# Rework of the last two chunks: a separate schedule for the final chunk on three engines, its pair products sent through DRAM in two half-chunk runs, and products issued before transposes in the second half of the chunk before it

A Trainium2 kernel in raw Bass, reviewed for correctness before it was run.

## The reference

~~~python
import numpy as np
import jax
import jax.numpy as jnp
def _softmax(x, axis=-1):
    return jax.nn.softmax(x, axis=axis)
def _gelu(x):
    return jax.nn.gelu(x, approximate=True)
def _silu(x):
    return jax.nn.silu(x)
def _sigmoid(x):
    return jax.nn.sigmoid(x)
def _layernorm(x, axis=-1, eps=1e-05):
    m = jnp.mean(x, axis=axis, keepdims=True)
    v = jnp.var(x, axis=axis, keepdims=True)
    return (x - m) / jnp.sqrt(v + eps)
def _scatter_add(tgt, idx, src, axis=0):
    return tgt.at[idx].add(src)
def _segment_sum(src, seg, n):
    return jax.ops.segment_sum(src, seg, n)
kernel_name = 'mk_dlrm_tower_d1_rec_r8_7bd7f4'
def setup_inputs(seed: int=0):
    np.random.seed(seed)
    _w = jnp.asarray
    def _rec_inputs():
        import jax
        import jax.numpy as jnp
        _tk = jax.random.key(seed)
        ids = jnp.stack([jax.random.randint(jax.random.fold_in(_tk, 200 + f), (2048,), 0, v, jnp.int32) for f, v in enumerate([125000, 12500, 12500, 12500, 12500, 1000, 12500, 12500, 12500, 1000, 12500, 1000, 1000, 1250, 1250, 12500, 1000, 1250, 1000, 1250, 1000, 1000, 1000, 1000, 1000, 1000])], axis=1)
        tbl_0 = 0.05 * jax.random.normal(jax.random.fold_in(_tk, 500 + 0), (125000, 128), jnp.float32)
        tbl_1 = 0.05 * jax.random.normal(jax.random.fold_in(_tk, 500 + 1), (12500, 128), jnp.float32)
        tbl_2 = 0.05 * jax.random.normal(jax.random.fold_in(_tk, 500 + 2), (12500, 128), jnp.float32)
        tbl_3 = 0.05 * jax.random.normal(jax.random.fold_in(_tk, 500 + 3), (12500, 128), jnp.float32)
        tbl_4 = 0.05 * jax.random.normal(jax.random.fold_in(_tk, 500 + 4), (12500, 128), jnp.float32)
        tbl_5 = 0.05 * jax.random.normal(jax.random.fold_in(_tk, 500 + 5), (1000, 128), jnp.float32)
        tbl_6 = 0.05 * jax.random.normal(jax.random.fold_in(_tk, 500 + 6), (12500, 128), jnp.float32)
        tbl_7 = 0.05 * jax.random.normal(jax.random.fold_in(_tk, 500 + 7), (12500, 128), jnp.float32)
        tbl_8 = 0.05 * jax.random.normal(jax.random.fold_in(_tk, 500 + 8), (12500, 128), jnp.float32)
        tbl_9 = 0.05 * jax.random.normal(jax.random.fold_in(_tk, 500 + 9), (1000, 128), jnp.float32)
        tbl_10 = 0.05 * jax.random.normal(jax.random.fold_in(_tk, 500 + 10), (12500, 128), jnp.float32)
        tbl_11 = 0.05 * jax.random.normal(jax.random.fold_in(_tk, 500 + 11), (1000, 128), jnp.float32)
        tbl_12 = 0.05 * jax.random.normal(jax.random.fold_in(_tk, 500 + 12), (1000, 128), jnp.float32)
        tbl_13 = 0.05 * jax.random.normal(jax.random.fold_in(_tk, 500 + 13), (1250, 128), jnp.float32)
        tbl_14 = 0.05 * jax.random.normal(jax.random.fold_in(_tk, 500 + 14), (1250, 128), jnp.float32)
        tbl_15 = 0.05 * jax.random.normal(jax.random.fold_in(_tk, 500 + 15), (12500, 128), jnp.float32)
        tbl_16 = 0.05 * jax.random.normal(jax.random.fold_in(_tk, 500 + 16), (1000, 128), jnp.float32)
        tbl_17 = 0.05 * jax.random.normal(jax.random.fold_in(_tk, 500 + 17), (1250, 128), jnp.float32)
        tbl_18 = 0.05 * jax.random.normal(jax.random.fold_in(_tk, 500 + 18), (1000, 128), jnp.float32)
        tbl_19 = 0.05 * jax.random.normal(jax.random.fold_in(_tk, 500 + 19), (1250, 128), jnp.float32)
        tbl_20 = 0.05 * jax.random.normal(jax.random.fold_in(_tk, 500 + 20), (1000, 128), jnp.float32)
        tbl_21 = 0.05 * jax.random.normal(jax.random.fold_in(_tk, 500 + 21), (1000, 128), jnp.float32)
        tbl_22 = 0.05 * jax.random.normal(jax.random.fold_in(_tk, 500 + 22), (1000, 128), jnp.float32)
        tbl_23 = 0.05 * jax.random.normal(jax.random.fold_in(_tk, 500 + 23), (1000, 128), jnp.float32)
        tbl_24 = 0.05 * jax.random.normal(jax.random.fold_in(_tk, 500 + 24), (1000, 128), jnp.float32)
        tbl_25 = 0.05 * jax.random.normal(jax.random.fold_in(_tk, 500 + 25), (1000, 128), jnp.float32)
        _rk = jax.random.fold_in(_tk, 7)
        r_dense_features = -0.000520686 + 1.00062 * jax.random.normal(jax.random.fold_in(_rk, 101), (2048, 128), jnp.float32)
        W_top1 = 0.0405887 * jax.random.normal(jax.random.fold_in(_tk, 801), (607, 512), jnp.float32)
        W_top2 = 0.0441942 * jax.random.normal(jax.random.fold_in(_tk, 802), (512, 256), jnp.float32)
        W_top3 = 0.0625 * jax.random.normal(jax.random.fold_in(_tk, 803), (256, 1), jnp.float32)
        b_top1 = jnp.zeros((512,), jnp.float32)
        b_top2 = jnp.zeros((256,), jnp.float32)
        return (r_dense_features, ids, tbl_0, tbl_1, tbl_2, tbl_3, tbl_4, tbl_5, tbl_6, tbl_7, tbl_8, tbl_9, tbl_10, tbl_11, tbl_12, tbl_13, tbl_14, tbl_15, tbl_16, tbl_17, tbl_18, tbl_19, tbl_20, tbl_21, tbl_22, tbl_23, tbl_24, tbl_25, W_top1, b_top1, W_top2, b_top2, W_top3)
    r_dense_features, ids, tbl_0, tbl_1, tbl_2, tbl_3, tbl_4, tbl_5, tbl_6, tbl_7, tbl_8, tbl_9, tbl_10, tbl_11, tbl_12, tbl_13, tbl_14, tbl_15, tbl_16, tbl_17, tbl_18, tbl_19, tbl_20, tbl_21, tbl_22, tbl_23, tbl_24, tbl_25, W_top1, b_top1, W_top2, b_top2, W_top3 = _rec_inputs()
    def _L0_rec_setup():
        import jax, jax.numpy as jnp
        import numpy as np
        B, F, D = (2048, 26, 128)
        key = jax.random.key(seed)
        k1, k2 = jax.random.split(key)
        dense_features = jax.random.normal(k1, (B, D), dtype=jnp.float32)
        sparse_values = jax.random.normal(k2, (B, F, D), dtype=jnp.float32)
        return {'dense_features': dense_features, 'sparse_values': sparse_values}
    _L0_rec_all = _L0_rec_setup()
    _L0_rec_in = {k: v for k, v in _L0_rec_all.items() if k in ()}
    del _L0_rec_all
    return {'r_dense_features': r_dense_features, 'ids': ids, 'tbl_0': tbl_0, 'tbl_1': tbl_1, 'tbl_2': tbl_2, 'tbl_3': tbl_3, 'tbl_4': tbl_4, 'tbl_5': tbl_5, 'tbl_6': tbl_6, 'tbl_7': tbl_7, 'tbl_8': tbl_8, 'tbl_9': tbl_9, 'tbl_10': tbl_10, 'tbl_11': tbl_11, 'tbl_12': tbl_12, 'tbl_13': tbl_13, 'tbl_14': tbl_14, 'tbl_15': tbl_15, 'tbl_16': tbl_16, 'tbl_17': tbl_17, 'tbl_18': tbl_18, 'tbl_19': tbl_19, 'tbl_20': tbl_20, 'tbl_21': tbl_21, 'tbl_22': tbl_22, 'tbl_23': tbl_23, 'tbl_24': tbl_24, 'tbl_25': tbl_25, 'W_top1': W_top1, 'b_top1': b_top1, 'W_top2': W_top2, 'b_top2': b_top2, 'W_top3': W_top3}
def reference(r_dense_features, ids, tbl_0, tbl_1, tbl_2, tbl_3, tbl_4, tbl_5, tbl_6, tbl_7, tbl_8, tbl_9, tbl_10, tbl_11, tbl_12, tbl_13, tbl_14, tbl_15, tbl_16, tbl_17, tbl_18, tbl_19, tbl_20, tbl_21, tbl_22, tbl_23, tbl_24, tbl_25, W_top1, b_top1, W_top2, b_top2, W_top3):
    import jax
    import jax.numpy as jnp
    def _L0_rec_ref(dense_features, sparse_values):
        import jax, jax.numpy as jnp
        import numpy as np
        B, F, D = (2048, 26, 128)
        sd = jnp.einsum('bfd,bd->bf', sparse_values, dense_features)
        ss = jnp.einsum('bfd,bgd->bfg', sparse_values, sparse_values)
        iu, ju = jnp.triu_indices(F, k=1)
        pairs = ss[:, iu, ju]
        return jnp.concatenate([dense_features, sd, pairs], axis=1)
    e = jnp.stack([tbl_0[ids[:, 0]], tbl_1[ids[:, 1]], tbl_2[ids[:, 2]], tbl_3[ids[:, 3]], tbl_4[ids[:, 4]], tbl_5[ids[:, 5]], tbl_6[ids[:, 6]], tbl_7[ids[:, 7]], tbl_8[ids[:, 8]], tbl_9[ids[:, 9]], tbl_10[ids[:, 10]], tbl_11[ids[:, 11]], tbl_12[ids[:, 12]], tbl_13[ids[:, 13]], tbl_14[ids[:, 14]], tbl_15[ids[:, 15]], tbl_16[ids[:, 16]], tbl_17[ids[:, 17]], tbl_18[ids[:, 18]], tbl_19[ids[:, 19]], tbl_20[ids[:, 20]], tbl_21[ids[:, 21]], tbl_22[ids[:, 22]], tbl_23[ids[:, 23]], tbl_24[ids[:, 24]], tbl_25[ids[:, 25]]], axis=1)
    z = _L0_rec_ref(r_dense_features, e)
    z = z.reshape(z.shape[0], -1)
    h = jnp.concatenate([z, r_dense_features], axis=1)
    h = jnp.maximum(h @ W_top1 + b_top1, 0.0)
    h = jnp.maximum(h @ W_top2 + b_top2, 0.0)
    y = h @ W_top3
    return y
_drawn_inputs = setup_inputs
def setup_inputs(seed=0):
    import zlib
    import numpy as np
    out = dict(_drawn_inputs(seed))
    spreads = {'b_top1': (0.0, 0.1), 'b_top2': (0.0, 0.1)}
    factors = {}
    for name, (base, spread) in spreads.items():
        noise = np.random.default_rng([zlib.crc32(name.encode()), seed]).standard_normal(out[name].shape)
        drawn = base * np.exp(spread * noise) if base else spread * noise
        out[name] = jnp.asarray(drawn.astype(out[name].dtype))
    for name, factor in factors.items():
        out[name] = (out[name] * factor).astype(out[name].dtype)
    return out
~~~

## The kernel before

This version passed the check below.

~~~python
import concourse.bass as bass
from concourse import mybir
from contextlib import ExitStack
FEATURES = 26
SMALL_ROWS = 1000
SMALL = 7
def vector_order(table_rows):
    small = [f for f in range(FEATURES) if table_rows[f] == SMALL_ROWS][:SMALL]
    return [f for f in range(FEATURES) if f not in small] + [FEATURES] + small
def pair_blocks():
    n, half = FEATURES, FEATURES // 2
    return [[(4 * t + 1, 4, n + 1, n),
             [(half, 1, n + 1, half), (half + half * (n + 1), 1, n + 1, half), (n * (n + 1) - half, 1, 1, half)][t]]
            for t in range(3)]
def pair_tiles():
    return [[divmod(first + d + step * i, FEATURES) for first, sequences, step, length in blocks
             for d in range(sequences) for i in range(length)] for blocks in pair_blocks()]
def dlrm_tower(nc: bass.Bass, dense, ids, small_ids, tables, w_pairs, w_top1, b_top1, w_top2, b_top2, w_top3, out):
    fp32, fp32r, i32 = mybir.dt.float32, mybir.dt.float32r, mybir.dt.int32
    ALU = mybir.AluOpType
    ACT = mybir.ActivationFunctionType
    B, D = dense.shape
    ORDER = vector_order([t.shape[0] for t in tables])
    V = len(ORDER)
    W = V - 1
    GATHERED = ORDER[:ORDER.index(FEATURES)]
    G = len(GATHERED)
    SMALLS = ORDER[G + 1:]
    P = 128
    CHUNK = 256
    NCHUNK = B // CHUNK
    Q = CHUNK // P
    S = 4
    PARTS = [(0, 0, 32), (1, 0, 64), (2, 32, 64), (2, 64, 96), (3, 64, S * V)]
    GROUPS = CHUNK // S
    SUBGROUPS = P // S
    BATCH = 8
    BATCHES = SUBGROUPS // BATCH
    KP = 125
    KS = SMALL_ROWS // KP
    HALF = KS // 2
    TILES = pair_tiles()
    KT, KR = len(TILES), len(TILES[0])
    H1 = w_top1.shape[1]
    H2 = w_top2.shape[1]
    J1, J2 = H1 // P, H2 // P
    TGROUPS = [list(range(v, min(v + 4, G + 1))) for v in range(0, G + 1, 4)]
    NT = len(TGROUPS)
    NPAIRS = (SMALL + 1) // 2
    FIRST_SMALLS = SMALL - SMALL // 2
    QUARTERS = [[0], [1], [2], list(range(3, NT))]
    T_PLACE, PAIR_PLACE, HALF_FILLS = [], [], 0
    for h, ts in enumerate(QUARTERS):
        if h % 2 == 1:
            PAIR_PLACE.append(HALF_FILLS)
            HALF_FILLS += 1
        for t in ts:
            T_PLACE.append(HALF_FILLS)
            HALF_FILLS += 1
    MLP_FILLS = 4
    START_T = [[t for t in (2 * pair, 2 * pair + 1) if t < NT] for pair in range(NPAIRS)]
    START_PAIR = [pair + sum(len(ts) for ts in START_T[:pair]) for pair in range(NPAIRS)]
    def t_fill(m, q, t):
        if isinstance(m, int) and m == 0 and q == 0:
            return START_PAIR[t // 2] + 1 + t % 2
        alone = isinstance(m, int) and m == NCHUNK - 1 and q == 1
        return NPAIRS + NT + HALF_FILLS * (Q * m + q - 1) + (t if alone else T_PLACE[t])
    def looked_up(q, h):
        i = BATCHES * q + h
        return i if SMALL == Q * BATCHES or i < SMALL - 1 else {Q * BATCHES - 1: SMALL - 1}.get(i)
    def small_fill(m, pair):
        if isinstance(m, int) and m == 0:
            return START_PAIR[pair]
        return NPAIRS + NT + HALF_FILLS * (Q * (m - 1) + pair // 2) + PAIR_PLACE[pair % 2]
    def standing(m, u):
        return m if isinstance(m, int) else 2 + u
    def following(m, u, q):
        if q + 1 < Q:
            return m, u, q + 1
        return None if isinstance(m, int) and m == NCHUNK - 1 else (m + 1, 1 - u, 0)
    products = nc.dram_tensor("products", (NCHUNK, V * W, S, GROUPS), fp32, kind="Internal").ap()
    ctx = ExitStack()
    with ctx:
        def sb(name, shape, dt=fp32):
            return ctx.enter_context(nc.sbuf_tensor(name, shape, dt))
        def pb(name, shape):
            return ctx.enter_context(nc.psum_tensor(name, shape, fp32))
        def sem(name):
            return ctx.enter_context(nc.semaphore(name))
        SLOTS = 2 * Q
        index = sb("index", [P, SLOTS, FEATURES], i32)
        rows = [sb(f"rows{n}", [P, (G + 1) * D]) for n in range(Q)]
        vec = [sb(f"vec{u}", [D, CHUNK * V]) for u in range(2)]
        gram = [sb(f"gram{u}", [P, 2, W, GROUPS]) for u in range(2)]
        pairs = sb("pairs", [KR + 1, KT, CHUNK])
        table_hi = sb("table_hi", [KP, SMALL, KS * D], fp32r)
        table_lo = sb("table_lo", [KP, SMALL, KS * D], fp32r)
        wanted = sb("wanted", [P, SMALL, CHUNK], i32)
        row_of = sb("row_of", [P, KS])
        onehot = sb("onehot", [KP, 2, HALF, CHUNK], fp32r)
        ident = sb("ident", [P, P])
        w1p = sb("w1p", [KR + 1, KT, H1])
        w1d = sb("w1d", [D, H1])
        w2_hi = sb("w2_hi", [P, J1, H2], fp32r)
        w2_lo = sb("w2_lo", [P, J1, H2], fp32r)
        b2 = sb("b2", [P, J2])
        w3 = sb("w3", [P, J2])
        hid1_hi = sb("hid1_hi", [P, J1, CHUNK], fp32r)
        hid1_lo = sb("hid1_lo", [P, J1, CHUNK], fp32r)
        hid2 = sb("hid2", [P, J2, CHUNK])
        y = hid2[0:1, 0, :]
        STAGES = 4
        RAW = KS * D
        staged = [gram[n // 2][:, :, :, :].rearrange("p e v n -> p (e v n)")[:, n % 2 * RAW:(n % 2 + 1) * RAW]
                  for n in range(STAGES)]
        w2_raw = staged[(SMALL + 1) % STAGES].rearrange("p (t n) -> p t n", t=J1)
        w1a, w1b = staged[SMALL % STAGES][:, 0:H1], staged[SMALL % STAGES][:, H1:2 * H1]
        psT = [pb(f"psT{i}", [P, 512]) for i in range(2)]
        psG = [pb(f"psG{i}", [P, 2, 512]) for i in range(2)]
        psM = [pb(f"psM{i}", [P, 2, CHUNK]) for i in range(2)]
        ident_zero = sem("ident_zero")
        constants_ready = sem("constants_ready")
        w_loaded = sem("w_loaded")
        wd_ready = sem("wd_ready")
        w2_hi_ready = sem("w2_hi_ready")
        w2_ready = sem("w2_ready")
        ones_ready = sem("ones_ready")
        staged_ready = [sem(f"staged_ready{n}") for n in range(STAGES)]
        hi_ready = sem("hi_ready")
        lo_ready = sem("lo_ready")
        wanted_ready = [sem(f"wanted_ready{i}") for i in range(2)]
        onehot_ready = sem("onehot_ready")
        onehot_used = sem("onehot_used")
        wanted_started = sem("wanted_started")
        gathers_started = sem("gathers_started")
        index_ready = [sem(f"index_ready{n}") for n in range(SLOTS)]
        dense_ready = [sem(f"dense_ready{q}") for q in range(Q)]
        rows_ready = [[sem(f"rows_ready{q}_{t}") for t in range(NT)] for q in range(Q)]
        t_full = sem("t_full")
        t_copied = sem("t_copied")
        gram_full = [sem(f"gram_full{i}") for i in range(2)]
        gram_copied = [sem(f"gram_copied{i}") for i in range(2)]
        gram_stored = sem("gram_stored")
        pairs_ready = sem("pairs_ready")
        mlp_full = sem("mlp_full")
        mlp_copied = sem("mlp_copied")
        hid1_split = sem("hid1_split")
        y_stored = sem("y_stored")
        G_IN = BATCHES // 2
        STORES = S
        LOADS = 2 * KT
        block = ctx.enter_context(nc.Block())
        def over_chunks(eng, step):
            for u in range(2):
                step(u, u, u == 0, False)
            with eng.Fori(1, NCHUNK // 2 - 1) as c:
                for u in range(2):
                    step(2 * c + u, u, False, False)
            for u in range(2):
                step(NCHUNK - 2 + u, u, False, u == 1)
        @block.gpsimd
        def _(pool):
            def gather(m, u, q):
                n = Q * u + q
                pool.wait_ge(index_ready[n], 16 * (m // 2 + 1) if isinstance(m, int) else 16 * ((m - u) // 2 + 1))
                for t, vs in enumerate(TGROUPS):
                    if not (isinstance(m, int) and m == 0):
                        pool.wait_ge(t_full, t_fill(m - 1, q, t) + 1)
                    if not isinstance(m, int):
                        pool.sem_inc(gathers_started, 1)
                    for v in vs:
                        if v < G:
                            pool.indirect_dma_start(
                                out=rows[q][:, v * D:(v + 1) * D], out_offset=None, in_=tables[GATHERED[v]],
                                in_offset=bass.IndirectOffsetOnAxis(ap=index[:, n, GATHERED[v]:GATHERED[v] + 1], axis=0),
                            ).then_inc(rows_ready[q][t], 16)
            def step(m, u, first, last):
                for q in range(Q):
                    gather(m, u, q)
            pool.memset(ident[:, :], 0.0).then_inc(ident_zero, 1)
            pool.memset(pairs[:, 0, :], 1.0).then_inc(ones_ready, 1)
            pool.iota(row_of[:, :], pattern=[[1, KS]], base=0, channel_multiplier=KS,
                      allow_small_or_imprecise_dtypes=True).then_inc(constants_ready, 1)
            pool.wait_ge(ident_zero, 1)
            pool.affine_select(out=ident[:, :], in_=ident[:, :], compare_op=ALU.not_equal, fill=1.0,
                               base=0, pattern=[[-1, P]], channel_multiplier=1).then_inc(constants_ready, 1)
            over_chunks(pool, step)
        @block.sync
        def _(sp):
            def load_index(m, u, q):
                at = m * CHUNK + q * P
                sp.dma_start(index[:, Q * u + q, :], ids[bass.ds(at, P), :]).then_inc(index_ready[Q * u + q], 16)
            def load_dense(m, q):
                at = m * CHUNK + q * P
                sp.dma_start(rows[q][:, G * D:], dense[bass.ds(at, P), :]).then_inc(dense_ready[q], 16)
            def load_wanted(m, i):
                a, b = ((0, FIRST_SMALLS), (FIRST_SMALLS, SMALL))[i]
                part = small_ids[a:b, bass.ds(m * CHUNK, CHUNK)]
                sp.dma_start(wanted[:, a:b, :], part.unsqueeze(0).broadcast_to([P, b - a, CHUNK]))\
                  .then_inc(wanted_ready[i], 16)
            def load_table(i):
                to = staged[i % STAGES]
                if i >= STAGES:
                    sp.wait_ge(lo_ready, i - STAGES + 1)
                if i < SMALL:
                    table = tables[SMALLS[i]].rearrange("(p k) d -> p (k d)", k=KS)
                    for p, n in ((0, 112), (112, KP - 112)):
                        sp.dma_start(to[p:p + n, :], table[p:p + n, :]).then_inc(staged_ready[i % STAGES], 16)
                elif i == SMALL:
                    sp.dma_start(w1a, w_top1[0:D, :]).then_inc(staged_ready[i % STAGES], 16)
                    sp.dma_start(w1b, w_top1[w_top1.shape[0] - D:, :]).then_inc(staged_ready[i % STAGES], 16)
                else:
                    for t in range(0, J1, 2):
                        sp.dma_start(w2_raw[:, t:t + 2, :], w_top2.rearrange("(t p) n -> p t n", p=P)[:, t:t + 2, :])\
                          .then_inc(staged_ready[i % STAGES], 16)
            def step(m, u, first, last):
                if first:
                    sp.dma_start(w1p[0:KR, :, :], w_pairs.rearrange("(t r) n -> r t n", r=KR)).then_inc(w_loaded, 16)
                    sp.dma_start(w1p[KR:KR + 1, 0, :], b_top1.unsqueeze(0)).then_inc(w_loaded, 16)
                    sp.dma_start(b2[:, :], b_top2).then_inc(w_loaded, 16)
                    sp.dma_start(w3[:, :], w_top3).then_inc(w_loaded, 16)
                more = not (isinstance(m, int) and m >= NCHUNK - 2)
                for q in range(Q):
                    if not last:
                        sp.wait_ge(t_full, t_fill(m, q, NT - 1) + 1)
                        load_dense(m + 1, q)
                    if more:
                        load_index(m + 2, u, q)
                        sp.wait_ge(onehot_ready, 2 * SMALL * (m + 1) + 2 * (FIRST_SMALLS, SMALL)[q])
                        if not isinstance(m, int):
                            sp.sem_inc(wanted_started, 1)
                        load_wanted(m + 2, q)
                for i in range(2):
                    sp.wait_ge(gram_copied[i], Q * G_IN * (m + 1))
                for s in range(S):
                    sp.dma_start(products[m, :, s, :].rearrange("(a b) n -> a b n", b=W),
                                 gram[u][V * s:V * (s + 1), s % 2, :, :]).then_inc(gram_stored, 16)
                sp.wait_ge(gram_stored, 16 * STORES * (m + 1))
                if first:
                    sp.wait_ge(ones_ready, 1)
                else:
                    sp.wait_ge(mlp_full, MLP_FILLS * (m - 1) + 2)
                for t, blocks in enumerate(pair_blocks()):
                    r = 0
                    for start, sequences, row_step, n in blocks:
                        base = products[m, start:start + 1, :, :]
                        size = S * GROUPS
                        part = bass.AP(tensor=base.tensor, offset=base.offset,
                                       ap=[[size, sequences], [row_step * size, n], [1, size]])
                        sp.dma_start(pairs[r:r + sequences * n, t, :], part).then_inc(pairs_ready, 16)
                        r += sequences * n
            load_index(0, 0, 0)
            load_wanted(0, 0)
            for i in range(2):
                load_table(i)
            load_index(0, 0, 1)
            load_dense(0, 0)
            load_wanted(0, 1)
            for i in range(2, STAGES):
                load_table(i)
            load_dense(0, 1)
            for i in range(STAGES, SMALL + 2):
                load_table(i)
            for q in range(Q):
                load_index(1, 1, q)
            for i in range(2):
                sp.wait_ge(onehot_ready, 2 * (FIRST_SMALLS, SMALL)[i])
                load_wanted(1, i)
            over_chunks(sp, step)
        def copy_products(copy, u, q, h):
            at = q * SUBGROUPS + h * BATCH
            for s, p, end in PARTS:
                last = copy(gram[u][p:end, s % 2, :, at:at + BATCH].rearrange("a b (k n) -> a k n b", k=2),
                            psG[h % 2][p:end, :, 0:4 * S * W]
                            .rearrange("a k (n s b) -> a k n s b", n=4, s=S)[:, :, :, s, :])
            return last
        def places(u, q, v, n):
            return vec[u][:, q * P * V:(q + 1) * P * V].rearrange("d (b v) -> d v b", v=V)[:, v:v + n, :]
        @block.scalar
        def _(act):
            def copy(o, i):
                return act.activation(o, i, ACT.Copy)
            def copy_pair(m, u, pair):
                act.wait_ge(t_full, small_fill(m, pair) + 1)
                i = small_fill(standing(m, u), pair)
                n = min(2, SMALL - 2 * pair)
                for q in range(Q):
                    last = copy(places(u, q, G + 1 + 2 * pair, n),
                                psT[i % 2][:, 0:n * CHUNK].rearrange("d (v q b) -> d q v b", v=n, q=Q)[:, q, :, :])
                return last
            def copy_transposes(m, u, q, t):
                act.wait_ge(t_full, t_fill(m, q, t) + 1)
                vs = TGROUPS[t]
                return copy(places(u, q, vs[0], len(vs)),
                            psT[t_fill(standing(m, u), q, t) % 2][:, 0:len(vs) * P].rearrange("d (v b) -> d v b", b=P))
            def mlp(m, h):
                if h == 0 and isinstance(m, int) and m == 0:
                    act.wait_ge(w_loaded, 16 * 4)
                act.wait_ge(mlp_full, MLP_FILLS * m + h + 1)
                if h < 2:
                    act.activation(hid1_hi[:, 2 * h:2 * h + 2, :], psM[h][:, :, :], ACT.Relu).then_inc(mlp_copied, 1)
                if h == 2:
                    if not (isinstance(m, int) and m == 0):
                        act.wait_ge(y_stored, 16 * m)
                    act.activation(hid2[:, 0, :], psM[0][:, 0, :], ACT.Relu, bias=b2[:, 0:1])
                    act.activation(hid2[:, 1, :], psM[0][:, 1, :], ACT.Relu, bias=b2[:, 1:2]).then_inc(mlp_copied, 1)
                if h == 3:
                    act.activation(y.rearrange("o (n s) -> o s n", s=S),
                                   psM[1][0:1, 0, :].rearrange("o (s n) -> o s n", s=S), ACT.Copy).then_inc(mlp_copied, 1)
                    act.wait_ge(mlp_copied, MLP_FILLS * (m + 1))
                    act.dma_start(out[bass.ds(m * CHUNK, CHUNK), :].rearrange("b o -> o b"), y).then_inc(y_stored, 16)
            def step(m, u, first, last):
                for q in range(Q):
                    after = following(m, u, q)
                    for h in range(BATCHES):
                        if h % 2 == 1 and not last:
                            copy_pair(m + 1, 1 - u, q * NPAIRS // 2 + h // 2).then_inc(t_copied, 1)
                        if after:
                            for t in QUARTERS[h]:
                                copy_transposes(*after, t).then_inc(t_copied, 1)
                        if q == 1 and not first and not last:
                            mlp(m - 1, h)
                        if h % 2 == 1:
                            act.wait_ge(gram_full[1], G_IN * (Q * m + q) + h // 2 + 1)
                            if q == 0 and h == 1:
                                if isinstance(m, int) and m < 2:
                                    act.wait_ge(lo_ready, SMALL)
                                    act.wait_ge(wd_ready, 1)
                                    act.wait_ge(w2_ready, 1)
                                else:
                                    act.wait_ge(gram_stored, 16 * STORES * (m - 1))
                            copy_products(copy, u, q, h).then_inc(gram_copied[1], 1)
                if last:
                    for h in range(MLP_FILLS):
                        mlp(m - 1, h)
            def upper(i):
                act.wait_ge(staged_ready[i % STAGES], 32 * (i // STAGES + 1))
                copy(table_hi[:, i, :], staged[i % STAGES][0:KP, :]).then_inc(hi_ready, 1)
            for i in range(STAGES):
                upper(i)
            for pair in range(NPAIRS):
                copy_pair(0, 0, pair).then_inc(t_copied, 1)
                for t in START_T[pair]:
                    copy_transposes(0, 0, 0, t).then_inc(t_copied, 1)
                for i in range(STAGES + 2 * pair, min(STAGES + 2 * pair + 2, SMALL)):
                    upper(i)
            act.wait_ge(staged_ready[(SMALL + 1) % STAGES], 32 * ((SMALL + 1) // STAGES + 1))
            copy(w2_hi[:, :, :], w2_raw).then_inc(w2_hi_ready, 1)
            over_chunks(act, step)
            for h in range(MLP_FILLS):
                mlp(NCHUNK - 1, h)
            act.wait_ge(y_stored, 16 * NCHUNK)
        @block.vector
        def _(dve):
            def copy(o, i):
                return dve.tensor_copy(o, i)
            def split(i):
                dve.wait_ge(staged_ready[i % STAGES], 32 * (i // STAGES + 1))
                dve.wait_ge(hi_ready, i + 1)
                dve.tensor_tensor(table_lo[:, i, :], staged[i % STAGES][0:KP, :], table_hi[:, i, :].bitcast(fp32),
                                  ALU.subtract).then_inc(lo_ready, 1)
            def onehots(m, i):
                if i in (0, FIRST_SMALLS):
                    dve.wait_ge(wanted_ready[i // FIRST_SMALLS], 16 * (m + 1))
                used = (2 * SMALL - NPAIRS) * m + 3 * (i // 2)
                for half in range(2):
                    if not (isinstance(m, int) and m == 0 and i == 0):
                        if i % 2 == 1:
                            dve.wait_ge(onehot_used, used + 1 + half)
                        elif half == 0:
                            dve.wait_ge(onehot_used, used)
                        elif i == 0:
                            dve.wait_ge(t_full, small_fill(m - 1, NPAIRS - 1) + 1)
                        else:
                            dve.wait_ge(t_full, small_fill(m, i // 2 - 1) + 1)
                    for k in range(HALF):
                        o = half * HALF + k
                        last = dve.tensor_scalar(onehot[:, half, k, :], wanted[0:KP, i, :], row_of[0:KP, o:o + 1], None,
                                                 ALU.is_equal)
                    last.then_inc(onehot_ready, 1)
            dve.wait_ge(constants_ready, 2)
            onehots(0, 0)
            split(0)
            for i in range(1, SMALL):
                split(i)
                onehots(0, i)
            dve.wait_ge(staged_ready[SMALL % STAGES], 32 * (SMALL // STAGES + 1))
            dve.tensor_tensor(w1d[:, :], w1a, w1b, ALU.add).then_inc(wd_ready, 1)
            dve.wait_ge(w2_hi_ready, 1)
            dve.tensor_tensor(w2_lo[:, :, :], w2_raw, w2_hi[:, :, :].bitcast(fp32), ALU.subtract).then_inc(w2_ready, 1)
            def lower(m, h):
                dve.wait_ge(mlp_copied, MLP_FILLS * m + h + 1)
                dve.scalar_tensor_tensor(hid1_lo[:, 2 * h:2 * h + 2, :], psM[h][:, :, :], 0.0,
                                         hid1_hi[:, 2 * h:2 * h + 2, :].bitcast(fp32), ALU.max, ALU.subtract)\
                   .then_inc(hid1_split, 1)
            def step(m, u, first, last):
                for q in range(Q):
                    for h in range(0, BATCHES, 2):
                        for g in (h, h + 1):
                            if not last and looked_up(q, g) is not None:
                                onehots(m + 1, looked_up(q, g))
                            if q == 1 and g in (1, 2) and not first and not last:
                                lower(m - 1, g - 1)
                        dve.wait_ge(gram_full[0], G_IN * (Q * m + q) + h // 2 + 1)
                        if q == 0 and h == 0 and not (isinstance(m, int) and m < 2):
                            dve.wait_ge(gram_stored, 16 * STORES * (m - 1))
                        copy_products(copy, u, q, h).then_inc(gram_copied[0], 1)
            over_chunks(dve, step)
            for m in (NCHUNK - 2, NCHUNK - 1):
                for h in range(2):
                    lower(m, h)
        @block.tensor
        def _(pe):
            def look_up(m, u, i):
                fill = small_fill(m, i // 2)
                bank = small_fill(standing(m, u), i // 2) % 2
                if i % 2 == 0 and not (isinstance(m, int) and m == 0 and i == 0):
                    pe.wait_ge(t_copied, fill - 1)
                if isinstance(m, int) and m == 0:
                    pe.wait_ge(lo_ready, i + 1)
                for half in range(2):
                    pe.wait_ge(onehot_ready, 2 * SMALL * m + 2 * i + half + 1)
                    for k in range(HALF):
                        o = half * HALF + k
                        for part in (table_hi, table_lo):
                            last = pe.matmul(psT[bank][:, i % 2 * CHUNK:(i % 2 + 1) * CHUNK],
                                             part[:, i, o * D:(o + 1) * D], onehot[:, half, k, :],
                                             start=o == 0 and part is table_hi, stop=o == KS - 1 and part is table_lo)
                    if (i % 2 == 1 or i == SMALL - 1) and half == 1:
                        last.then_inc(t_full, 1)
                    else:
                        last.then_inc(onehot_used, 1)
            def transposes(m, u, q, t):
                vs = TGROUPS[t]
                bank = t_fill(standing(m, u), q, t) % 2
                pe.wait_ge(rows_ready[q][t], 16 * (m + 1) * len([v for v in vs if v < G]))
                if G in vs:
                    pe.wait_ge(dense_ready[q], 16 * (m + 1))
                if not (isinstance(m, int) and m == 0 and q == 0 and t == 0):
                    pe.wait_ge(t_copied, t_fill(m, q, t) - 1)
                for v in vs:
                    last = pe.transpose(psT[bank][:, v % 4 * P:(v % 4 + 1) * P], rows[q][:, v * D:(v + 1) * D], ident[:, :])
                last.then_inc(t_full, 1)
            def batch_products(m, u, q, h):
                if not (isinstance(m, int) and m == 0 and q == 0 and h < 2):
                    pe.wait_ge(gram_copied[h % 2], G_IN * (Q * m + q) + h // 2)
                for g in range(BATCH):
                    at = (q * P + (h * BATCH + g) * S) * V
                    mine = vec[u][:, at:at + S * V]
                    last = pe.matmul(psG[h % 2][0:S * V, g // 4, g % 4 * S * W:(g % 4 + 1) * S * W], mine,
                                     mine.rearrange("d (s v) -> d s v", v=V)[:, :, 0:W], start=True, stop=True)
                last.then_inc(gram_full[h % 2], 1)
            def mlp(m, u, h):
                if h == 0:
                    if isinstance(m, int) and m == 0:
                        pe.wait_ge(w_loaded, 16 * 4)
                        pe.wait_ge(wd_ready, 1)
                    else:
                        pe.wait_ge(mlp_copied, MLP_FILLS * m)
                    pe.wait_ge(pairs_ready, 16 * LOADS * (m + 1))
                if h < 2:
                    for j in range(2 * h, 2 * h + 2):
                        to = psM[h][:, j % 2, :]
                        pe.matmul(to, w1d[:, j * P:(j + 1) * P],
                                  vec[u][:, :].rearrange("d (n s v) -> d s n v", s=S, v=V)[:, :, :, G],
                                  start=True, stop=False)
                        for t in range(KT):
                            end = KR + 1 if t == 0 else KR
                            last = pe.matmul(to, w1p[0:end, t, j * P:(j + 1) * P], pairs[0:end, t, :],
                                             start=False, stop=t == KT - 1)
                if h == 2:
                    if isinstance(m, int) and m == 0:
                        pe.wait_ge(w2_ready, 1)
                    for j in range(J2):
                        for t in range(J1):
                            if j == 0 and t % 2 == 0:
                                pe.wait_ge(hid1_split, 2 * m + t // 2 + 1)
                            for w, x in ((w2_hi, hid1_hi), (w2_hi, hid1_lo), (w2_lo, hid1_hi)):
                                last = pe.matmul(psM[0][:, j, :], w[:, t, j * P:(j + 1) * P], x[:, t, :],
                                                 start=t == 0 and w is w2_hi and x is hid1_hi,
                                                 stop=t == J1 - 1 and w is w2_lo)
                if h == 3:
                    pe.wait_ge(mlp_copied, MLP_FILLS * m + 3)
                    for t in range(J2):
                        last = pe.matmul(psM[1][0:1, 0, :], w3[:, t:t + 1], hid2[:, t, :], start=t == 0, stop=t == J2 - 1)
                last.then_inc(mlp_full, 1)
            def step(m, u, first, last):
                for q in range(Q):
                    after = following(m, u, q)
                    for h in range(BATCHES):
                        if not last and looked_up(q, h) is not None:
                            look_up(m + 1, 1 - u, looked_up(q, h))
                        if after:
                            for t in QUARTERS[h]:
                                transposes(*after, t)
                        if q == 1 and not first and not last:
                            mlp(m - 1, 1 - u, h)
                        if h == 0:
                            pe.wait_ge(t_copied, t_fill(m, q, NT - 1) + 1)
                        batch_products(m, u, q, h)
                if last:
                    for h in range(MLP_FILLS):
                        mlp(m - 1, 1 - u, h)
            pe.wait_ge(constants_ready, 2)
            for pair in range(NPAIRS):
                for i in range(2 * pair, min(2 * pair + 2, SMALL)):
                    look_up(0, 0, i)
                for t in START_T[pair]:
                    transposes(0, 0, 0, t)
            over_chunks(pe, step)
            for h in range(MLP_FILLS):
                mlp(NCHUNK - 1, 1, h)
def _pair_rows(table_rows):
    triangle = {}
    for f in range(FEATURES):
        for g in range(f + 1, FEATURES):
            triangle[f, g] = len(triangle)
    order = vector_order(table_rows)
    found = []
    for tile in pair_tiles():
        for a, b in tile:
            f, g = sorted((order[a], order[b]))
            found.append(128 + f if g == FEATURES else 128 + FEATURES + triangle[f, g])
    assert len(set(found)) == len(found) == len(triangle) + FEATURES
    return found
def kernel(**inputs):
    import numpy as _np
    import concourse.bacc as _bacc
    from concourse import mybir as _mybir
    from concourse.bass_utils import run_bass_kernel_spmd as _run
    nc = _bacc.Bacc("TRN2", target_bir_lowering=False, num_devices=1)
    arrays = {}
    def given(name, a):
        a = _np.ascontiguousarray(a)
        arrays[f"in_{name}"] = a
        return nc.dram_tensor(f"in_{name}", a.shape, _mybir.dt.from_np(a.dtype), kind="ExternalInput").ap()
    own = {n: given(n, inputs[n]) for n in ["r_dense_features", "ids", "W_top1", "b_top1", "W_top2"]}
    own |= {n: given(n, _np.asarray(inputs[n]).reshape(-1, 128).T) for n in ["b_top2", "W_top3"]}
    tables = [given(f"tbl_{f}", inputs[f"tbl_{f}"]) for f in range(FEATURES)]
    table_rows = [t.shape[0] for t in tables]
    small = vector_order(table_rows)[-SMALL:]
    small_ids = given("small_ids", _np.asarray(inputs["ids"]).T[small])
    w_pairs = given("W_pairs", _np.asarray(inputs["W_top1"])[_pair_rows(table_rows)])
    out = nc.dram_tensor("out", (inputs["ids"].shape[0], 1), _mybir.dt.float32, kind="ExternalOutput").ap()
    dlrm_tower(nc, own["r_dense_features"], own["ids"], small_ids, tables, w_pairs, own["W_top1"], own["b_top1"],
               own["W_top2"], own["b_top2"], own["W_top3"], out)
    return _run(nc, [arrays], core_ids=[0]).results[0]["out"]
~~~

## The change

The change shortens the tail of the kernel, where no later chunk is left to hide the trip of the pair products through DRAM. The last chunk's products are stored and reloaded in two runs of 128 samples, so the first half travels while the second half is still being computed. ScalarE, VectorE and TensorE get an explicit `last_step`. In the second half of chunk 6 the products are issued ahead of the next transposes, so that its store can start earlier.

~~~diff
--- before.py
+++ after.py
@@ -73,13 +73,15 @@
             return START_PAIR[pair]
         return NPAIRS + NT + HALF_FILLS * (Q * (m - 1) + pair // 2) + PAIR_PLACE[pair % 2]
     def standing(m, u):
         return m if isinstance(m, int) else 2 + u
+    def products_first(m, q):
+        return isinstance(m, int) and m == NCHUNK - 2 and q == 1
     def following(m, u, q):
         if q + 1 < Q:
             return m, u, q + 1
         return None if isinstance(m, int) and m == NCHUNK - 1 else (m + 1, 1 - u, 0)
-    products = nc.dram_tensor("products", (NCHUNK, V * W, S, GROUPS), fp32, kind="Internal").ap()
+    products = nc.dram_tensor("products", (NCHUNK - 1 + Q, V * W * CHUNK), fp32, kind="Internal").ap()
     ctx = ExitStack()
     with ctx:
         def sb(name, shape, dt=fp32):
             return ctx.enter_context(nc.sbuf_tensor(name, shape, dt))
@@ -149,16 +151,19 @@
         G_IN = BATCHES // 2
         STORES = S
         LOADS = 2 * KT
         block = ctx.enter_context(nc.Block())
-        def over_chunks(eng, step):
+        def over_chunks(eng, step, last_step=None):
             for u in range(2):
                 step(u, u, u == 0, False)
             with eng.Fori(1, NCHUNK // 2 - 1) as c:
                 for u in range(2):
                     step(2 * c + u, u, False, False)
-            for u in range(2):
-                step(NCHUNK - 2 + u, u, False, u == 1)
+            step(NCHUNK - 2, 0, False, False)
+            if last_step:
+                last_step(NCHUNK - 1, 1)
+            else:
+                step(NCHUNK - 1, 1, False, True)
         @block.gpsimd
         def _(pool):
             def gather(m, u, q):
                 n = Q * u + q
@@ -229,26 +234,34 @@
                         sp.wait_ge(onehot_ready, 2 * SMALL * (m + 1) + 2 * (FIRST_SMALLS, SMALL)[q])
                         if not isinstance(m, int):
                             sp.sem_inc(wanted_started, 1)
                         load_wanted(m + 2, q)
+                for q in range(Q) if last else [None]:
+                    through_dram(m, u, q)
+            def through_dram(m, u, q):
+                run, groups, samples = m, slice(None), slice(None)
+                if q is not None:
+                    run, groups, samples = m + q, slice(q * SUBGROUPS, (q + 1) * SUBGROUPS), slice(q * P, (q + 1) * P)
+                size = CHUNK if q is None else P
+                mine = products[run, 0:V * W * size]
                 for i in range(2):
-                    sp.wait_ge(gram_copied[i], Q * G_IN * (m + 1))
+                    sp.wait_ge(gram_copied[i], G_IN * (Q * m + (Q if q is None else q + 1)))
                 for s in range(S):
-                    sp.dma_start(products[m, :, s, :].rearrange("(a b) n -> a b n", b=W),
-                                 gram[u][V * s:V * (s + 1), s % 2, :, :]).then_inc(gram_stored, 16)
-                sp.wait_ge(gram_stored, 16 * STORES * (m + 1))
-                if first:
+                    sp.dma_start(mine.rearrange("(a b s n) -> a b s n", a=V, b=W, s=S)[:, :, s, :],
+                                 gram[u][V * s:V * (s + 1), s % 2, :, groups]).then_inc(gram_stored, 16)
+                sp.wait_ge(gram_stored, 16 * STORES * (run + 1))
+                if isinstance(m, int) and m == 0:
                     sp.wait_ge(ones_ready, 1)
+                elif q == 1:
+                    sp.wait_ge(pairs_ready, 16 * LOADS * run)
                 else:
                     sp.wait_ge(mlp_full, MLP_FILLS * (m - 1) + 2)
                 for t, blocks in enumerate(pair_blocks()):
                     r = 0
                     for start, sequences, row_step, n in blocks:
-                        base = products[m, start:start + 1, :, :]
-                        size = S * GROUPS
-                        part = bass.AP(tensor=base.tensor, offset=base.offset,
+                        part = bass.AP(tensor=mine.tensor, offset=mine.offset + start * size,
                                        ap=[[size, sequences], [row_step * size, n], [1, size]])
-                        sp.dma_start(pairs[r:r + sequences * n, t, :], part).then_inc(pairs_ready, 16)
+                        sp.dma_start(pairs[r:r + sequences * n, t, samples], part).then_inc(pairs_ready, 16)
                         r += sequences * n
             load_index(0, 0, 0)
             load_wanted(0, 0)
             for i in range(2):
@@ -304,36 +317,53 @@
                         act.wait_ge(y_stored, 16 * m)
                     act.activation(hid2[:, 0, :], psM[0][:, 0, :], ACT.Relu, bias=b2[:, 0:1])
                     act.activation(hid2[:, 1, :], psM[0][:, 1, :], ACT.Relu, bias=b2[:, 1:2]).then_inc(mlp_copied, 1)
                 if h == 3:
-                    act.activation(y.rearrange("o (n s) -> o s n", s=S),
-                                   psM[1][0:1, 0, :].rearrange("o (s n) -> o s n", s=S), ACT.Copy).then_inc(mlp_copied, 1)
+                    size = P if isinstance(m, int) and m == NCHUNK - 1 else CHUNK
+                    for c in range(0, CHUNK, size):
+                        copied = act.activation(y[:, c:c + size].rearrange("o (n s) -> o s n", s=S),
+                                                psM[1][0:1, 0, c:c + size].rearrange("o (s n) -> o s n", s=S), ACT.Copy)
+                    copied.then_inc(mlp_copied, 1)
                     act.wait_ge(mlp_copied, MLP_FILLS * (m + 1))
                     act.dma_start(out[bass.ds(m * CHUNK, CHUNK), :].rearrange("b o -> o b"), y).then_inc(y_stored, 16)
+            def batch(m, u, q, h):
+                act.wait_ge(gram_full[1], G_IN * (Q * m + q) + h // 2 + 1)
+                if q == 0 and h == 1:
+                    if isinstance(m, int) and m < 2:
+                        act.wait_ge(lo_ready, SMALL)
+                        act.wait_ge(wd_ready, 1)
+                        act.wait_ge(w2_ready, 1)
+                    else:
+                        act.wait_ge(gram_stored, 16 * STORES * (m - 1))
+                copy_products(copy, u, q, h).then_inc(gram_copied[1], 1)
             def step(m, u, first, last):
                 for q in range(Q):
-                    after = following(m, u, q)
                     for h in range(BATCHES):
-                        if h % 2 == 1 and not last:
+                        if h % 2 == 1:
                             copy_pair(m + 1, 1 - u, q * NPAIRS // 2 + h // 2).then_inc(t_copied, 1)
-                        if after:
-                            for t in QUARTERS[h]:
-                                copy_transposes(*after, t).then_inc(t_copied, 1)
-                        if q == 1 and not first and not last:
+                            if products_first(m, q):
+                                batch(m, u, q, h)
+                        for t in QUARTERS[h]:
+                            copy_transposes(*following(m, u, q), t).then_inc(t_copied, 1)
+                        if q == 1 and not first:
                             mlp(m - 1, h)
-                        if h % 2 == 1:
-                            act.wait_ge(gram_full[1], G_IN * (Q * m + q) + h // 2 + 1)
-                            if q == 0 and h == 1:
-                                if isinstance(m, int) and m < 2:
-                                    act.wait_ge(lo_ready, SMALL)
-                                    act.wait_ge(wd_ready, 1)
-                                    act.wait_ge(w2_ready, 1)
-                                else:
-                                    act.wait_ge(gram_stored, 16 * STORES * (m - 1))
-                            copy_products(copy, u, q, h).then_inc(gram_copied[1], 1)
-                if last:
-                    for h in range(MLP_FILLS):
-                        mlp(m - 1, h)
+                        if h % 2 == 1 and not products_first(m, q):
+                            batch(m, u, q, h)
+            def last_step(m, u):
+                for h in range(BATCHES):
+                    if h % 2 == 1:
+                        batch(m, u, 0, h)
+                    if h == BATCHES - 1:
+                        mlp(m - 1, 0)
+                    copy_transposes(m, u, 1, h).then_inc(t_copied, 1)
+                mlp(m - 1, 1)
+                copy_transposes(m, u, 1, NT - 1).then_inc(t_copied, 1)
+                for h in range(1, BATCHES, 2):
+                    batch(m, u, 1, h)
+                for h in range(2, MLP_FILLS):
+                    mlp(m - 1, h)
+                for h in range(MLP_FILLS):
+                    mlp(m, h)
             def upper(i):
                 act.wait_ge(staged_ready[i % STAGES], 32 * (i // STAGES + 1))
                 copy(table_hi[:, i, :], staged[i % STAGES][0:KP, :]).then_inc(hi_ready, 1)
             for i in range(STAGES):
@@ -345,11 +375,9 @@
                 for i in range(STAGES + 2 * pair, min(STAGES + 2 * pair + 2, SMALL)):
                     upper(i)
             act.wait_ge(staged_ready[(SMALL + 1) % STAGES], 32 * ((SMALL + 1) // STAGES + 1))
             copy(w2_hi[:, :, :], w2_raw).then_inc(w2_hi_ready, 1)
-            over_chunks(act, step)
-            for h in range(MLP_FILLS):
-                mlp(NCHUNK - 1, h)
+            over_chunks(act, step, last_step)
             act.wait_ge(y_stored, 16 * NCHUNK)
         @block.vector
         def _(dve):
             def copy(o, i):
@@ -392,24 +420,32 @@
                 dve.wait_ge(mlp_copied, MLP_FILLS * m + h + 1)
                 dve.scalar_tensor_tensor(hid1_lo[:, 2 * h:2 * h + 2, :], psM[h][:, :, :], 0.0,
                                          hid1_hi[:, 2 * h:2 * h + 2, :].bitcast(fp32), ALU.max, ALU.subtract)\
                    .then_inc(hid1_split, 1)
+            def batch(m, u, q, h):
+                dve.wait_ge(gram_full[0], G_IN * (Q * m + q) + h // 2 + 1)
+                if q == 0 and h == 0 and not (isinstance(m, int) and m < 2):
+                    dve.wait_ge(gram_stored, 16 * STORES * (m - 1))
+                copy_products(copy, u, q, h).then_inc(gram_copied[0], 1)
             def step(m, u, first, last):
                 for q in range(Q):
                     for h in range(0, BATCHES, 2):
                         for g in (h, h + 1):
-                            if not last and looked_up(q, g) is not None:
+                            if looked_up(q, g) is not None:
                                 onehots(m + 1, looked_up(q, g))
-                            if q == 1 and g in (1, 2) and not first and not last:
+                            if q == 1 and g in (1, 2) and not first:
                                 lower(m - 1, g - 1)
-                        dve.wait_ge(gram_full[0], G_IN * (Q * m + q) + h // 2 + 1)
-                        if q == 0 and h == 0 and not (isinstance(m, int) and m < 2):
-                            dve.wait_ge(gram_stored, 16 * STORES * (m - 1))
-                        copy_products(copy, u, q, h).then_inc(gram_copied[0], 1)
-            over_chunks(dve, step)
-            for m in (NCHUNK - 2, NCHUNK - 1):
+                        batch(m, u, q, h)
+            def last_step(m, u):
+                for h in range(0, BATCHES, 2):
+                    batch(m, u, 0, h)
+                for h in range(2):
+                    lower(m - 1, h)
+                for h in range(0, BATCHES, 2):
+                    batch(m, u, 1, h)
                 for h in range(2):
                     lower(m, h)
+            over_chunks(dve, step, last_step)
         @block.tensor
         def _(pe):
             def look_up(m, u, i):
                 fill = small_fill(m, i // 2)
@@ -449,25 +485,28 @@
                     mine = vec[u][:, at:at + S * V]
                     last = pe.matmul(psG[h % 2][0:S * V, g // 4, g % 4 * S * W:(g % 4 + 1) * S * W], mine,
                                      mine.rearrange("d (s v) -> d s v", v=V)[:, :, 0:W], start=True, stop=True)
                 last.then_inc(gram_full[h % 2], 1)
-            def mlp(m, u, h):
+            def mlp(m, u, h, q=None):
+                samples, groups, landed = slice(None), slice(None), m + 1
+                if q is not None:
+                    samples, groups, landed = slice(q * P, (q + 1) * P), slice(q * SUBGROUPS, (q + 1) * SUBGROUPS), m + 1 + q
                 if h == 0:
                     if isinstance(m, int) and m == 0:
                         pe.wait_ge(w_loaded, 16 * 4)
                         pe.wait_ge(wd_ready, 1)
-                    else:
+                    elif q != 1:
                         pe.wait_ge(mlp_copied, MLP_FILLS * m)
-                    pe.wait_ge(pairs_ready, 16 * LOADS * (m + 1))
+                    pe.wait_ge(pairs_ready, 16 * LOADS * landed)
                 if h < 2:
                     for j in range(2 * h, 2 * h + 2):
-                        to = psM[h][:, j % 2, :]
+                        to = psM[h][:, j % 2, samples]
                         pe.matmul(to, w1d[:, j * P:(j + 1) * P],
-                                  vec[u][:, :].rearrange("d (n s v) -> d s n v", s=S, v=V)[:, :, :, G],
+                                  vec[u][:, :].rearrange("d (n s v) -> d s n v", s=S, v=V)[:, :, groups, G],
                                   start=True, stop=False)
                         for t in range(KT):
                             end = KR + 1 if t == 0 else KR
-                            last = pe.matmul(to, w1p[0:end, t, j * P:(j + 1) * P], pairs[0:end, t, :],
+                            last = pe.matmul(to, w1p[0:end, t, j * P:(j + 1) * P], pairs[0:end, t, samples],
                                              start=False, stop=t == KT - 1)
                 if h == 2:
                     if isinstance(m, int) and m == 0:
                         pe.wait_ge(w2_ready, 1)
@@ -482,35 +521,51 @@
                 if h == 3:
                     pe.wait_ge(mlp_copied, MLP_FILLS * m + 3)
                     for t in range(J2):
                         last = pe.matmul(psM[1][0:1, 0, :], w3[:, t:t + 1], hid2[:, t, :], start=t == 0, stop=t == J2 - 1)
-                last.then_inc(mlp_full, 1)
+                if q != 0:
+                    last.then_inc(mlp_full, 1)
+            def subchunk_products(m, u, q, h):
+                if h == 0:
+                    pe.wait_ge(t_copied, t_fill(m, q, NT - 1) + 1)
+                batch_products(m, u, q, h)
             def step(m, u, first, last):
                 for q in range(Q):
-                    after = following(m, u, q)
                     for h in range(BATCHES):
-                        if not last and looked_up(q, h) is not None:
+                        if looked_up(q, h) is not None:
                             look_up(m + 1, 1 - u, looked_up(q, h))
-                        if after:
-                            for t in QUARTERS[h]:
-                                transposes(*after, t)
-                        if q == 1 and not first and not last:
+                        if products_first(m, q):
+                            subchunk_products(m, u, q, h)
+                        for t in QUARTERS[h]:
+                            transposes(*following(m, u, q), t)
+                        if q == 1 and not first:
                             mlp(m - 1, 1 - u, h)
-                        if h == 0:
-                            pe.wait_ge(t_copied, t_fill(m, q, NT - 1) + 1)
-                        batch_products(m, u, q, h)
-                if last:
-                    for h in range(MLP_FILLS):
-                        mlp(m - 1, 1 - u, h)
+                        if not products_first(m, q):
+                            subchunk_products(m, u, q, h)
+            def last_step(m, u):
+                for h in range(BATCHES):
+                    subchunk_products(m, u, 0, h)
+                    if h == BATCHES - 1:
+                        mlp(m - 1, 1 - u, 0)
+                    transposes(m, u, 1, h)
+                mlp(m - 1, 1 - u, 1)
+                transposes(m, u, 1, NT - 1)
+                for h in range(BATCHES):
+                    subchunk_products(m, u, 1, h)
+                for h in range(2, MLP_FILLS):
+                    mlp(m - 1, 1 - u, h)
+                for q in range(Q):
+                    for h in range(2):
+                        mlp(m, u, h, q)
+                for h in range(2, MLP_FILLS):
+                    mlp(m, u, h)
             pe.wait_ge(constants_ready, 2)
             for pair in range(NPAIRS):
                 for i in range(2 * pair, min(2 * pair + 2, SMALL)):
                     look_up(0, 0, i)
                 for t in START_T[pair]:
                     transposes(0, 0, 0, t)
-            over_chunks(pe, step)
-            for h in range(MLP_FILLS):
-                mlp(NCHUNK - 1, 1, h)
+            over_chunks(pe, step, last_step)
 def _pair_rows(table_rows):
     triangle = {}
     for f in range(FEATURES):
         for g in range(f + 1, FEATURES):
~~~

## The check

The check is the build for the chip, then a run in the instruction-level simulator with its race detector on. The run must end, and the outputs must be finite and agree with the reference within bounds. The ways it can end:

A. it passes
B. a data race: two accesses to the same memory (SBUF, PSUM or DRAM) that nothing orders, a PSUM bank conflict among them
C. a semaphore race: a wait that different increments can meet, or an increment or clear that is not ordered with a wait and can change what the wait sees
D. deadlock or hang: instructions wait on each other for ever, whether the build finds the cycle, the simulator stops, or the run times out
E. NaN or inf turns up in an output or on the way
F. wrong values: finite, but they differ from the reference by more than the check allows
G. a read of memory that was never written or still holds another tile's data, or an access out of bounds
H. the build refuses the kernel: no space, an operand or instruction that the hardware rules do not allow, or a check of the builder such as low-precision accumulation
I. the chip stops the program with an error

## The review, before the run

Constants: V=27, W=26, NT=5, NPAIRS=4, HALF_FILLS=7, G_IN=2, STORES=4, LOADS=6, NCHUNK=8.

**Transpose fills.** `t_fill(7,1,t)` is 107+t. `last_step` issues t=0..3 in the loop and `NT - 1` after it, and ScalarE copies them in the same order, so the banks alternate correctly. Products of (7,0) wait for `t_copied` ≥ 107 and those of (7,1) for 112. The total is 112 fills, as before.

**Chunk 6, q=1, products first.** `subchunk_products(6,0,1,0)` needs `t_copied` ≥ 100, the fills up to (6,1,4). ScalarE takes `copy_pair`, `batch`, `copy_transposes`, `mlp`; TensorE runs look-up, products, transposes, mlp. VectorE reaches `batch(6,0,1,0)` after `lower(5,0)`. That needs `mlp_copied` ≥ 21, which ScalarE supplies at h=0. TensorE's h=2 products then need `gram_copied[0]` ≥ 27, so there is no cycle. At h=3, T4 needs `t_copied` ≥ 105. Pair 3 (fill 104) is copied before ScalarE waits on `gram_full[1]`, and TensorE issues those products before T3.

**Last step, cross-engine order.**
- `mlp(6,0,0)` on TensorE needs `pairs_ready` ≥ 672. SP supplies that after `gram_copied` ≥ 28 and `mlp_full` ≥ 22, both reached in chunk 6.
- ScalarE finishes `batch(7,1,0,3)` before waiting for `mlp_full` ≥ 25.
- T3 needs 109 copies and T4 needs 110; ScalarE has made 110 by then.
- VectorE's `lower(6,1)` needs `mlp_copied` ≥ 26. ScalarE gives it before copying T4, so `gram_copied[0]` ≥ 31 for h=2 of (7,1) is reachable.

**DRAM runs.** Runs 7 and 8 fit the `NCHUNK - 1 + Q` = 9 rows. SP waits for `gram_copied` ≥ 30 and then 32, and for `gram_stored` ≥ 512 and then 576. Run 7's 128-sample rows end at 702·128 = 89856, which is the slice length. The highest pair row read is 701, so no unwritten DRAM is read. For full chunks the flat layout `(a b s n)` gives the old addresses.

**`pairs`.** The first half-load waits for `mlp_full` ≥ 26, after both first-layer reads of chunk 6. The second writes columns 128:256 only and first waits for `pairs_ready` ≥ 768. TensorE's waits at 768 and 864 therefore cannot be met by increments of the wrong run. The ones row (117) is untouched.

**psM.** Each psM tensor fills one 2 KiB bank. A start clears written-bits over the whole bank, as the Trainium skill's PSUM page states, so interleaved groups would lose sums. Here each (q, j) group finishes before the next starts, and cleared bits leave finished data intact. `mlp(7,...,0,0)` waits for `mlp_copied` ≥ 28. VectorE's reads of chunk 6 are covered by `hid1_split` ≥ 14 inside `mlp(6,2)`. Only q=1 increments `mlp_full`, so ScalarE's wait of 29 sees both halves; totals reach 32.

**Column order.** Half q holds `q*128 + s*32 + n` in both `pairs` and the dense operand (`groups`). The h=3 copy undoes this per 128 columns, giving sample `128q + 4n + s`. The two copies into `y` share one increment on the later one, a pattern already used for `hid2`.

**Other reuse.** `vec[1]` column G is rewritten by the copy of T4 of (7,0), after both first-layer fills of `mlp(5)` on TensorE's queue. `vec[0]` is not rewritten while `mlp(6)` reads it. `gram[1]` for chunk 7 waits for `gram_stored` ≥ 384, the stores of chunks 0 to 5. `hid1_hi`, `hid1_lo` and `y_stored` keep their old ordering.

**Symbolic chunks.** `mine.offset + start * size` adds a constant to the offset form that the old code already passed to `bass.AP`.

**Least trusted place.** The store of `gram[u][..., groups]` for q=0 runs while ScalarE and VectorE write columns 32:64 of the same rows, with nothing ordering them. The bytes are disjoint, and only a detector using bounding ranges would object. The old version already had ScalarE and VectorE writing interleaved columns of `gram`, and four interleaved DRAM stores in flight together, so strided disjointness is evidently tracked.

Chances: A 0.87, B 0.04, C 0.02, D 0.02, E 0.005, F 0.02, G 0.01, H 0.01, I 0.005.

Forecast: A

## The result

The version passed the check.

## Which parts matter

Each of these was run through the same check:

- the change without its part at lines 153 to 241 (from `def over_chunks(eng, step):`) of the kernel before: was refused by the build ("IndexError: too many indices for AP: access pattern is 2-dimensional, but 4 were indexed /   line 190, in dlrm_tower: @block.sync /   line 269, in _: over_chunks(sp, step)")
- the change without its part at lines 246 to 335 (from `base = products[m, start:start + 1, :, :]`) of the kernel before: was refused by the build ("IndexError: too many indices for AP: access pattern is 2-dimensional, but 4 were indexed /   line 284, in _: over_chunks(sp, step) /   line 157, in over_chunks: step(u, u, u == 0, False)")

## Why

The version holds because the half-chunk traffic of the last chunk has its own counts, and because every engine's tail meets the others in a compatible order. The run with the race detector passed. The two runs with a part left out show only that the parts touching `products` belong together.

**The DRAM tensor.** Its declaration is now two-dimensional, `(NCHUNK - 1 + Q, V * W * CHUNK)`. With either half of SyncE's new code left out, old four-index code such as `products[m, start:start + 1, :, :]` remains, and the build stops with "IndexError: too many indices for AP". In the full change, chunks 0 to 6 use runs 0 to 6 and the two halves of chunk 7 use runs 7 and 8. Nine rows suffice. A half run holds 27·26·128 = 89856 values, and the highest pair row, 701, lies inside it.

**The `pairs` buffer.** The first half-load of chunk 7 waits for `mlp_full` ≥ 4·6 + 2 = 26, so both first-layer fills of chunk 6 have read the buffer. The second half-load waits on `sp.wait_ge(pairs_ready, 16 * LOADS * run)`, which is 768. TensorE waits for 768 for the first half and 864 for the second. Without that wait, loads of both runs could be in flight on one semaphore, and increments of run 8 could help to meet the wait for run 7. That would be a semaphore race (not run).

**One count for two halves.** `if q != 0: last.then_inc(mlp_full, 1)` makes the pair of half-passes count once. ScalarE's wait for 29 therefore covers both column ranges of `psM[0]`. An increment from each half would let ScalarE start its Relu while the second half of chunk 7 was still unwritten, in a bank that TensorE had still to write (not run).

**The written-bits of `psM`.** Each `psM` tensor is one 2 KiB bank. The Trainium skill's page on PSUM says that a starting matmul clears the written-bits of the whole bank on the quadrants it writes, but not the data. In `mlp` the dense matmul and the three pair tiles for one `j` and one `q` run consecutively, so no other start falls inside an open sum. On a chip, interleaving the halves inside the `t` loop would lose partial sums and give wrong values (not run).

**Column order.** Half `q` holds sample 128q + 4n + s at column 128q + 32s + n, both in `pairs[..., samples]` and in the dense operand sliced by `groups`. The output copy uses `size = P` for chunk 7 and undoes the order per 128 columns. Keeping the old 256-column rearrangement would permute the outputs (not run).

**The tails of three engines.** In code order TensorE issues the products of (7,0) with T0 to T2 of (7,1) between them, `mlp(m - 1, 1 - u, 0)`, T3, the next MLP fill, T4, and then the products of (7,1). ScalarE follows with the matching copies. T3 needs 109 copies and T4 needs 110, and ScalarE has made 110 before it waits for `mlp_full` ≥ 25. VectorE runs both `lower` calls of chunk 6 before the batches of (7,1), and ScalarE has made `mlp_copied` 26 before it copies T4.

**Storing half of `gram` while the other half is written.** The store of `gram[u][..., groups]` for the first half is not ordered against the copies into columns 32 to 63. The bytes are disjoint, and the detector did not object.

The evidence does not settle the effect of the new order in chunk 6 (`products_first`) or of the separate tails taken one at a time: the two parts left out held the `last_step` argument of `over_chunks` and ScalarE's new step and tail beside SyncE's code, and both runs stopped at build before any of it could matter. No timing is printed, so the intended gain is not shown either.

## On a chip

The pass leaves open how the four interleaved stores into `products` behave on a chip: the half-chunk runs are 32 fp32 values, 128 bytes, and the skill page on DMA says that transfers under 512 bytes make the engine read, modify and write. That page does not say whether neighbouring runs written at the same time are at risk, and the earlier version already stored 256-byte runs. Whether the tail becomes shorter on a chip rests on nothing shown.

## The review in hindsight

The forecast of A was right. The deciding step was to treat the last chunk as two runs and to count both sides: "TensorE's waits at 768 and 864 therefore cannot be met by increments of the wrong run", together with "Only q=1 increments `mlp_full`, so ScalarE's wait of 29 sees both halves". These close two of the places where splitting a chunk could have broken counts that are kept per chunk; the review recounted `gram_copied` and `gram_stored` as well.

The review also put the tails of the engines side by side with values, such as 109 and 110 copies for T3 and T4, which closed the deadlock question without a run.

Its least trusted place, the store of half of `gram` beside writes to the other half, turned out to be accepted. The argument there came from the earlier version, where ScalarE and VectorE already wrote interleaved columns and interleaved DRAM stores were in flight together. That was sound reasoning about a detector whose rules are not shown.

One line is thin: "`vec[0]` is not rewritten while `mlp(6)` reads it" is stated without its reason. The reason is that `last_step` issues no look-ups and only transposes of chunk 7, which go to `vec[1]`.

## What to carry to other kernels

When one iteration is split into halves, recount every semaphore that was kept per iteration: either the half-passes count once, or all waits move to the finer unit. Where both halves share a load semaphore and a wait names the first half's count, hold back the second half's loads until the first half's full count has arrived. Where halves share a PSUM bank, finish one accumulation before the next start, because a start clears the written-bits of the whole bank on its quadrants. When a scratch tensor's shape changes, change its stores and loads together; both runs with a part left out failed at build on this.
